# A change to a kernel

A Trainium2 kernel in Tile for eight cores. Each change is traced through the code before it is run; then its result is given, and at the end why.

## The inputs

From the reference program:

~~~python
kernel_name = 'mk_seq_postln_d1_jaxref_r4_92fd38'
_drawn_inputs = setup_float32
def setup_float32(seed: int=0):
    np.random.seed(seed)
    _w = jnp.asarray
    def _L0_attn_setup():
        import jax, jax.numpy as jnp
        import numpy as np
        EMBED_DIM = 256
        PROJ_DIM = 64
        key = jax.random.key(0)
        kx, kq, kk = jax.random.split(key, 3)
        x = jax.random.normal(kx, (8, 1024, EMBED_DIM), dtype=jnp.float32)
        scale = 1.0 / PROJ_DIM ** 0.5
        q_proj = jax.random.normal(kq, (EMBED_DIM, PROJ_DIM), dtype=jnp.float32) * scale
        k_proj = jax.random.normal(kk, (EMBED_DIM, PROJ_DIM), dtype=jnp.float32) * scale
        return {'x': x, 'q_proj': q_proj, 'k_proj': k_proj}
    _L0_attn_in = _L0_attn_setup()
    def _L0_ffn_setup():
        import jax, jax.numpy as jnp
        import numpy as np
        B, S, D, H, E, F, K = (2, 256, 256, 16, 8, 1024, 2)
        EPS = 1e-05
        def _layernorm(x, g, b):
            mu = jnp.mean(x, axis=-1, keepdims=True)
            var = jnp.mean(jnp.square(x - mu), axis=-1, keepdims=True)
            return (x - mu) * jax.lax.rsqrt(var + EPS) * g + b
        key = jax.random.key(0)
        ks = jax.random.split(key, 12)
        w = lambda k, shape: jax.random.normal(k, shape, dtype=jnp.float32) * 0.02
        return {'x': jax.random.normal(ks[0], (B, S, D), dtype=jnp.float32), 'ln1_g': jnp.ones((D,), jnp.float32), 'ln1_b': jnp.zeros((D,), jnp.float32), 'ln2_g': jnp.ones((D,), jnp.float32), 'ln2_b': jnp.zeros((D,), jnp.float32), 'Wq': w(ks[1], (D, D)), 'Wk': w(ks[2], (D, D)), 'Wv': w(ks[3], (D, D)), 'Wo': w(ks[4], (D, D)), 'Wg': w(ks[5], (D, E)), 'W1': w(ks[6], (E, D, F)), 'b1': jnp.zeros((E, F), jnp.float32), 'W2': w(ks[7], (E, F, D)), 'b2': jnp.zeros((E, D), jnp.float32)}
    _L0_ffn_in = _L0_ffn_setup()
    _d = {'L0_attn_x': _L0_attn_in['x'], 'L0_attn_q_proj': _L0_attn_in['q_proj'], 'L0_attn_k_proj': _L0_attn_in['k_proj'], 'L0_ffn_ln1_g': _L0_ffn_in['ln1_g'], 'L0_ffn_ln1_b': _L0_ffn_in['ln1_b'], 'L0_ffn_ln2_g': _L0_ffn_in['ln2_g'], 'L0_ffn_ln2_b': _L0_ffn_in['ln2_b'], 'L0_ffn_Wq': _L0_ffn_in['Wq'], 'L0_ffn_Wk': _L0_ffn_in['Wk'], 'L0_ffn_Wv': _L0_ffn_in['Wv'], 'L0_ffn_Wo': _L0_ffn_in['Wo'], 'L0_ffn_Wg': _L0_ffn_in['Wg'], 'L0_ffn_W1': _L0_ffn_in['W1'], 'L0_ffn_b1': _L0_ffn_in['b1'], 'L0_ffn_W2': _L0_ffn_in['W2'], 'L0_ffn_b2': _L0_ffn_in['b2']}
    _x0 = _d['L0_attn_x']
    _d['L0_attn_x'] = jax.random.normal(jax.random.fold_in(jax.random.key(0), 1), (1, 4096, 256), dtype=_x0.dtype)
    del _x0
    return _d
def setup_float32(seed=0):
    import zlib
    import numpy as np
    out = dict(_drawn_inputs(seed))
    spreads = {'L0_ffn_ln1_g': (1.0, 0.6),
     'L0_ffn_ln1_b': (0.0, 0.8),
     'L0_ffn_ln2_g': (1.0, 0.6),
     'L0_ffn_ln2_b': (0.0, 0.409),
     'L0_ffn_b1': (0.0, 0.618),
     'L0_ffn_b2': (0.0, 0.1)}
    factors = {'L0_ffn_Wq': 8.0, 'L0_ffn_Wk': 8.0}
    for name, (base, spread) in spreads.items():
        noise = np.random.default_rng([zlib.crc32(name.encode()), seed]).standard_normal(out[name].shape)
        drawn = base * np.exp(spread * noise) if base else spread * noise
        out[name] = jnp.asarray(drawn.astype(out[name].dtype))
    for name, factor in factors.items():
        out[name] = (out[name] * factor).astype(out[name].dtype)
    return out
def setup_inputs():
    return {k: jnp.asarray(v).astype(jnp.bfloat16) for k, v in setup_float32(0).items()}
~~~

## The kernel

This version passes the check below.

~~~python
import concourse.bass as bass
import concourse.tile as tile
from concourse import mybir
from concourse.masks import make_identity
BF = mybir.dt.bfloat16
F32 = mybir.dt.float32
U32 = mybir.dt.uint32
ACT = mybir.ActivationFunctionType
ALU = mybir.AluOpType
AX = mybir.AxisListType
GROUPS = [list(range(8))]
EPS = 1e-5
NB = 4
NE = 8
def input_shard_spec():
    return {"L0_attn_x": (None, ("core_a", "core_b", "hbm"), None)}
def kernel(tc, ins, outs):
    nc = tc.nc
    out = outs[0]
    x = ins["L0_attn_x"]
    from contextlib import ExitStack
    with ExitStack() as es:
        const = es.enter_context(tc.sbuf_pool(name="const", bufs=1))
        work = es.enter_context(tc.sbuf_pool(name="work", bufs=2))
        one = es.enter_context(tc.sbuf_pool(name="one", bufs=1))
        pro_cm = tc.sbuf_pool(name="pro", bufs=1)
        pro = pro_cm.__enter__()
        pacc = es.enter_context(tc.psum_pool(name="pacc", bufs=1))
        pms = es.enter_context(tc.psum_pool(name="pms", bufs=1))
        psc_cm = tc.psum_pool(name="psc", bufs=2)
        psc = psc_cm.__enter__()
        nc.scalar.preload_act_table_set("natural_log_exp_and_others")
        def score_tile(shape, dt=F32):
            return psc.tile(shape, dt, name="score", tag="score", padded_shape=None) if False else psc.tile(shape, dt, name="score", tag="score")
        def misc_tile(shape, dt=F32):
            return pms.tile(shape, dt, name="misc", tag="misc")
        ident = const.tile([128, 128], BF, name="ident")
        make_identity(nc, ident[:])
        xs = pro.tile([128, 4, 256], BF, name="xs")
        nc.sync.dma_start(out=xs[:], in_=x[0, :, :].rearrange("(p t) d -> p t d", t=4))
        wqk = pro.tile([128, 2, 2, 64], BF, name="wqk")
        nc.sync.dma_start(out=wqk[:, 0], in_=ins["L0_attn_k_proj"][:, :].rearrange("(c p) e -> p c e", p=128))
        nc.sync.dma_start(out=wqk[:, 1], in_=ins["L0_attn_q_proj"][:, :].rearrange("(c p) e -> p c e", p=128))
        wraw = pro.tile([128, 2, 2, 256], BF, name="wraw")
        nc.scalar.dma_start(out=wraw[:, 0], in_=ins["L0_ffn_Wq"][:, :].rearrange("(c p) e -> p c e", p=128))
        nc.scalar.dma_start(out=wraw[:, 1], in_=ins["L0_ffn_Wk"][:, :].rearrange("(c p) e -> p c e", p=128))
        rows = const.tile([72, 128], BF, name="rows")
        nc.sync.dma_start(out=rows[0:64, :], in_=ins["L0_ffn_b1"][:, :].rearrange("e (c p) -> (e c) p", p=128))
        for n, nm in enumerate(["ln1_g", "ln1_b", "ln2_g", "ln2_b"]):
            nc.sync.dma_start(out=rows[64 + 2 * n : 66 + 2 * n, :], in_=ins["L0_ffn_" + nm][:].rearrange("(c p) -> c p", p=128))
        wv = const.tile([128, 2, 256], BF, name="wv")
        nc.sync.dma_start(out=wv[:], in_=ins["L0_ffn_Wv"][:, :].rearrange("(c p) e -> p c e", p=128))
        wo = const.tile([128, 4, 256], BF, name="wo")
        nc.gpsimd.memset(wo[:], 0.0)
        for j in range(4):
            nc.sync.dma_start(
                out=wo[32 * j : 32 * j + 16, :, :], in_=ins["L0_ffn_Wo"][:, :].rearrange("(g j e) d -> j e g d", g=4, j=4)[j]
            )
        wg = const.tile([128, 2, 8], BF, name="wg")
        nc.sync.dma_start(out=wg[:], in_=ins["L0_ffn_Wg"][:, :].rearrange("(c p) e -> p c e", p=128))
        b2 = const.tile([8, 256], BF, name="b2")
        nc.sync.dma_start(out=b2[:], in_=ins["L0_ffn_b2"][:, :])
        w1 = const.tile([128, 8, 2, 1024], BF, name="w1")
        w2 = const.tile([128, 8, 8, 256], BF, name="w2")
        bones = const.tile([128, 4, 32], BF, name="bones")
        nc.vector.memset(bones[:], 0.0)
        for j in range(4):
            nc.vector.memset(bones[32 * j : 32 * j + 32, j, 16:17], 1.0)
        selc = const.tile([128, 4], BF, name="selc")
        for j in range(4):
            nc.vector.tensor_copy(selc[:, j : j + 1], ident[:, 32 * j + 16 : 32 * j + 17])
        onesc = const.tile([128, 1], BF, name="onesc")
        nc.vector.memset(onesc[:], 1.0)
        eps2 = const.tile([128, 1], F32, name="eps2")
        nc.vector.memset(eps2[:], EPS * EPS)
        epsb = const.tile([128, 1], F32, name="epsb")
        nc.vector.memset(epsb[:], EPS)
        kpad = const.tile([128, 2, 2, 4, 4, 32], BF, name="kpad")
        nc.vector.memset(kpad[:], 0.0)
        iota8 = const.tile([128, 8], F32, name="iota8")
        for e in range(NE):
            nc.vector.memset(iota8[:, e : e + 1], float(e))
        order = tc.manual_schedule(engines={mybir.EngineType.PE, mybir.EngineType.Activation})
        order.__enter__()
        def warm(n):
            p = misc_tile([128, 512])
            for _ in range(n):
                nc.tensor.matmul(p[:], lhsT=ident[:], rhs=kpad[:, 0, 0].rearrange("p g j e -> p (g j e)"), start=True, stop=True)
        xT = pro.tile([128, 2, 4, 128], BF, name="xT", tag="xT")
        for c in range(2):
            pt = score_tile([128, 4, 128], BF)
            for t in range(4):
                nc.tensor.transpose(pt[:, t, :], xs[:, t, c * 128 : c * 128 + 128], ident[:])
            if c == 0:
                nc.vector.tensor_copy(xT[:, 0], pt[:])
            else:
                nc.scalar.copy(xT[:, 1], pt[:])
        pk = misc_tile([128, 4, 64])
        for t in range(4):
            for c in range(2):
                nc.tensor.matmul(pk[:, t, :], lhsT=xT[:, c, t, :], rhs=wqk[:, 0, c, :], start=c == 0, stop=c == 1)
        kp = pro.tile([128, 4, 64], BF, name="kp", tag="kp")
        nc.scalar.activation(kp[:], pk[:], ACT.Exp)
        pq = score_tile([64, 512])
        for c in range(2):
            nc.tensor.matmul(pq[:], lhsT=wqk[:, 1, c, :], rhs=xT[:, c].rearrange("p t k -> p (t k)"), start=c == 0, stop=c == 1)
        pkv = score_tile([64, 256])
        for t in range(4):
            nc.tensor.matmul(pkv[:], lhsT=kp[:, t, :], rhs=xs[:, t, :], start=t == 0, stop=t == 3)
        kvp = pro.tile([64, 256], BF, name="kvp")
        nc.vector.tensor_copy(kvp[:], pkv[:])
        kva = pro.tile([64, 8, 256], BF, name="kva")
        with tc.collective(replica_groups=GROUPS, shared_outs=[kva[:]], sems=1) as cc:
            cc.remote_dma_broadcast_einops(kva[:], kvp[:], remote_sem=cc.sems[0], repeat="R p f -> S p R f")
            cc.wait_inc(cc.sems[0], 16, acquire=[kva[:]])
        qp = pro.tile([64, 512], BF, name="qp")
        nc.scalar.activation(qp[:], pq[:], ACT.Exp)
        for n in range(2):
            nc.vector.tensor_copy(
                kpad[:, n, :, :, :, 0:16], wraw[:, n].rearrange("p c (g j e) -> p c g j e", g=4, j=4)
            )
        vecs = const.tile([128, 72], F32, name="vecs")
        pv = misc_tile([128, 72], BF)
        nc.tensor.transpose(pv[:], rows[:], ident[0:72, 0:72])
        nc.vector.tensor_copy(vecs[:], pv[:])
        b1v = vecs[:, 0:64]
        pcm = misc_tile([128, 4])
        nc.tensor.matmul(pcm[:, 0:1], lhsT=bones[:].rearrange("p a b -> p (a b)"), rhs=onesc[:], start=True, stop=True)
        cm = const.tile([128, 1], F32, name="cm")
        nc.vector.tensor_scalar(cm[:], pcm[:, 0:1], 1.0 / 32, None, op0=ALU.mult)
        ncm = const.tile([128, 1], F32, name="ncm")
        nc.vector.tensor_scalar(ncm[:], pcm[:, 0:1], -1.0 / 32, None, op0=ALU.mult)
        pz = misc_tile([128, 4])
        for t in range(4):
            nc.tensor.matmul(pz[:, t : t + 1], lhsT=qp[:, t * 128 : t * 128 + 128], rhs=onesc[0:64, :], start=True, stop=True, skip_group_check=True)
        zr = const.tile([128, 4], F32, name="zr")
        nc.vector.tensor_scalar(zr[:], pz[:], 1e-8, None, op0=ALU.add)
        nc.vector.reciprocal(zr[:], zr[:])
        pks = misc_tile([64, 256])
        for r in range(8):
            nc.tensor.matmul(pks[:], lhsT=ident[0:64, 0:64], rhs=kva[:, r, :], start=r == 0, stop=r == 7)
        kvs = pro.tile([64, 256], BF, name="kvs")
        nc.vector.tensor_copy(kvs[:], pks[:])
        y = const.tile([128, 4, 256], F32, name="y")
        mv = const.tile([128, 4, 2], F32, name="mv")
        r2 = const.tile([128, 4], F32, name="r2")
        nmr = const.tile([128, 4], F32, name="nmr")
        pns = []
        for u in range(2):
            pn = score_tile([128, 2, 256])
            pns.append(pn)
            for v in range(2):
                t = 2 * u + v
                nc.tensor.matmul(pn[:, v, :], lhsT=qp[:, t * 128 : t * 128 + 128], rhs=kvs[:], start=True, stop=True, skip_group_check=True)
        warm(7)
        hx = pro.tile([128, 4, 256], BF, name="hx")
        hT = const.tile([128, 2, 512], BF, name="hT")
        x1 = y
        for u in range(2):
            for t in (2 * u, 2 * u + 1):
                nc.vector.scalar_tensor_tensor(y[:, t, :], pns[u][:, t - 2 * u, :], zr[:, t : t + 1], xs[:, t, :], op0=ALU.mult, op1=ALU.add)
                st = work.tile([128, 6], F32, name="st")
                nc.vector.bn_stats(st[:], y[:, t, :])
                nc.vector.bn_aggr(mv[:, t, :], st[:])
            sl = slice(2 * u, 2 * u + 2)
            nc.scalar.activation(r2[:, sl], mv[:, sl, 1], ACT.Ln, scale=1.0 + EPS, bias=eps2[:])
            nc.scalar.activation(r2[:, sl], r2[:, sl], ACT.Exp, scale=-0.5)
            if u == 0:
                nc.vector.scalar_tensor_tensor(nmr[:, sl], mv[:, sl, 0], -1.0, r2[:, sl], op0=ALU.mult, op1=ALU.mult)
            for t in (2 * u, 2 * u + 1):
                if u == 0:
                    nc.scalar.activation(hx[:, t, :], y[:, t, :], ACT.Identity, scale=r2[:, t : t + 1], bias=nmr[:, t : t + 1])
                else:
                    nc.vector.tensor_scalar(hx[:, t, :], y[:, t, :], mv[:, t, 0:1], r2[:, t : t + 1], op0=ALU.subtract, op1=ALU.mult)
        for u in range(2):
            ph = score_tile([128, 2, 2, 128], BF)
            for v in range(2):
                for c in range(2):
                    nc.tensor.transpose(ph[:, c, v, :], hx[:, 2 * u + v, c * 128 : c * 128 + 128], ident[:])
            for c in range(2):
                dst = hT[:, c, u * 256 : u * 256 + 256]
                src = ph[:, c].rearrange("p t k -> p (t k)")
                if u == 0:
                    nc.scalar.activation(dst, src, ACT.Identity, scale=vecs[:, 64 + c : 65 + c], bias=vecs[:, 66 + c : 67 + c])
                else:
                    nc.vector.tensor_scalar(dst, src, vecs[:, 64 + c : 65 + c], vecs[:, 66 + c : 67 + c], op0=ALU.mult, op1=ALU.add)
        hall = const.tile([128, 8, 2, 512], BF, name="hall")
        with tc.collective(replica_groups=GROUPS, shared_outs=[hall[:]], sems=1) as cc:
            cc.remote_dma_broadcast_einops(hall[:], hT[:], remote_sem=cc.sems[0], repeat="R p c f -> S p R c f")
            cc.wait_inc(cc.sems[0], 16, acquire=[hall[:]])
        def rstd(dst, var):
            nc.scalar.activation(dst, var, ACT.Ln, bias=epsb[:])
            nc.scalar.activation(dst, dst, ACT.Exp, scale=-0.5)
        KT = const.tile([128, 4, 4096], BF, name="KT")
        V = const.tile([128, 32, 16, 17], BF, name="V")
        nc.gpsimd.memset(V[:, :, :, 16:17], 1.0)
        QT = const.tile([128, 4, 512], BF, name="QT")
        bones2 = bones[:].rearrange("p a b -> p (a b)")
        pid = nc.tensor.partition_id()
        def own(c, o, n):
            return hT[:, c, o : o + n]
        def k_one(s, src, g):
            p = misc_tile([128, 512])
            for c in range(2):
                nc.tensor.matmul(p[:], lhsT=kpad[:, 1, c, g].rearrange("p j e -> p (j e)"), rhs=src(c, 0, 512), start=c == 0, stop=c == 1)
            nc.vector.tensor_scalar(KT[:, g, s * 512 : s * 512 + 512], p[:], cm[:], None, op0=ALU.add)
        def v_proj(s, src, tiles=None):
            for t2 in range(2):
                p = (tiles or misc_tile)([128, 2, 256])
                for u in range(2):
                    t = 2 * t2 + u
                    for c in range(2):
                        nc.tensor.matmul(p[:, u, :], lhsT=src(c, t * 128, 128), rhs=wv[:, c, :], start=c == 0, stop=c == 1)
                nc.vector.tensor_copy(
                    V[:, s * 4 + 2 * t2 : s * 4 + 2 * t2 + 2, :, 0:16], p[:].rearrange("p u (h e) -> p u h e", h=16)
                )
                yield
        def kv_other(s):
            slot = (pid + s) & 7
            def src(c, o, n):
                return hall[:, bass.ds(slot, 1), c, o : o + n].rearrange("p a f -> p (a f)")
            for g in range(4):
                k_one(s, src, g)
                yield
            yield from v_proj(s, src)
        I32 = mybir.dt.int32
        def half_bits(dst, src, scale=1.0):
            nc.vector.tensor_scalar(dst.bitcast(I32), src.bitcast(I32), 0.5, 532487669.0, op0=ALU.mult, op1=ALU.add)
        def q_mm(q, g):
            for c in range(2):
                nc.tensor.matmul(q, lhsT=kpad[:, 0, c, g].rearrange("p j e -> p (j e)"), rhs=hT[:, c, :], start=c == 0, stop=c == 1)
        def k_mm(p, g):
            for c in range(2):
                nc.tensor.matmul(p, lhsT=kpad[:, 1, c, g].rearrange("p j e -> p (j e)"), rhs=hT[:, c, :], start=c == 0, stop=c == 1)
        def v_mm(p, t2):
            for u in range(2):
                t = 2 * t2 + u
                for c in range(2):
                    nc.tensor.matmul(
                        p[:, u * 256 : u * 256 + 256], lhsT=hT[:, c, t * 128 : t * 128 + 128], rhs=wv[:, c, :],
                        start=c == 0, stop=c == 1, skip_group_check=True,
                    )
        def q_shift(g, sq, base, p2):
            nc.tensor.matmul(p2, lhsT=bones2, rhs=sq, start=True, stop=True)
            nq = one.tile([128, 512], F32, name="nq", tag="nq")
            half_bits(nq[:], p2)
            nc.vector.scalar_tensor_tensor(QT[:, g, :], nq[:], kap[:, g : g + 1], base, op0=ALU.mult, op1=ALU.add)
        def qk_own(g):
            k_one(0, own, g)
            yield
            q = misc_tile([128, 512])
            q_mm(q[:], g)
            nc.vector.tensor_copy(QT[:, g, :], q[:])
            sq = one.tile([128, 512], BF, name="sq", tag="sq")
            nc.vector.tensor_tensor(sq[:], QT[:, g, :], QT[:, g, :], op=ALU.mult)
            yield
            p2 = misc_tile([128, 512])
            q_shift(g, sq[:], QT[:, g, :], p2[:])
            yield
        pk64 = misc_tile([128, 4, 64])
        for g in range(4):
            for c in range(2):
                nc.tensor.matmul(
                    pk64[:, g, :], lhsT=kpad[:, 1, c, g].rearrange("p j e -> p (j e)"), rhs=hT[:, c, 0:64],
                    start=c == 0, stop=c == 1, skip_group_check=True,
                )
        sk64 = pro.tile([128, 4, 64], BF, name="sk64", tag="kp")
        nc.scalar.activation(sk64[:], pk64[:], ACT.Square)
        sa = score_tile([128, 3, 512])
        k_mm(sa[:, 0], 0)
        k_mm(sa[:, 1], 1)
        v_mm(sa[:, 2], 0)
        sb = score_tile([128, 3, 512])
        q_mm(sb[:, 0], 0)
        q_mm(sb[:, 1], 1)
        v_mm(sb[:, 2], 1)
        pkn = misc_tile([128, 4, 64])
        nc.tensor.matmul(pkn[:], lhsT=bones2, rhs=sk64[:], start=True, stop=True)
        kap = const.tile([128, 4], F32, name="kap")
        nc.vector.tensor_reduce(kap[:], pkn[:], axis=AX.X, op=ALU.add)
        half_bits(kap[:], kap[:])
        nc.vector.tensor_scalar(kap[:], kap[:], ncm[:], 2.75 / (1024.0**0.5), op0=ALU.mult, op1=ALU.mult)
        sqs = pro.tile([128, 2, 512], BF, name="sqs", tag="xT")
        for g in range(2):
            nc.scalar.activation(KT[:, g, 0:512], sa[:, g], ACT.Identity, bias=cm[:])
            nc.scalar.activation(sqs[:, g], sb[:, g], ACT.Square)
            q_shift(g, sqs[:, g], sb[:, g], (pacc.tile([128, 512], F32, name="acc", tag="acc") if g == 0 else misc_tile([128, 512]))[:])
        for t2, big in ((0, sa), (1, sb)):
            nc.scalar.copy(V[:, 2 * t2 : 2 * t2 + 2, :, 0:16], big[:, 2].rearrange("p (u h e) -> p u h e", u=2, h=16))
        nc.vector.tensor_copy(w1[0:1, :, 0, 0], hall[0:1, :, 0, 0])
        nc.vector.tensor_copy(w2[0:1, :, 0, 0], hall[0:1, :, 0, 0])
        for e in range(NE):
            nc.sync.dma_start(out=w1[:, e], in_=ins["L0_ffn_W1"][e].rearrange("(c p) f -> p c f", p=128))
        for e in range(NE):
            nc.sync.dma_start(out=w2[:, e], in_=ins["L0_ffn_W2"][e].rearrange("(c p) d -> p c d", p=128))
        r1 = const.tile([128, 4], F32, name="r1")
        def finish_x1():
            rstd(r1[:], mv[:, :, 1])
            for t in range(4):
                nc.vector.tensor_scalar(x1[:, t, :], y[:, t, :], mv[:, t, 0:1], r1[:, t : t + 1], op0=ALU.subtract, op1=ALU.mult)
            yield
        pro_cm.__exit__(None, None, None)
        ptp = es.enter_context(tc.sbuf_pool(name="ptp", bufs=4, reuse_waits="tile"))
        part = const.tile([128, 4, 512], F32, name="part")
        fin = const.tile([128, 4, 256], BF, name="fin")
        xx = const.tile([128, 4, 256], F32, name="xx")
        evs = [hall[:].rearrange("p r c f -> p (r c f)")[:, b * 2048 : b * 2048 + 2048].rearrange("p (r f) -> p r f", r=8) for b in range(NB)]
        acc = pacc.tile([128, 512], F32, name="acc", tag="acc")
        nc.vector.memset(acc[:], 0.0)
        state = {}
        tail = [False]
        spare = []
        def bank(shape, dt=F32):
            return (spare[0].tile(shape, dt, name="tb", tag="tb") if tail[0] else misc_tile(shape, dt))[:]
        def ln_stats(src):
            st = work.tile([128, 6], F32, name="st")
            nc.vector.bn_stats(st[:], src)
            m2 = work.tile([128, 2], F32, name="m2")
            nc.vector.bn_aggr(m2[:], st[:])
            return m2
        def ln_apply(dst, src, m2):
            rr = work.tile([128, 1], F32, name="rr")
            rstd(rr[:], m2[:, 1:2])
            nc.vector.tensor_scalar(dst, src, m2[:, 0:1], rr[:], op0=ALU.subtract, op1=ALU.mult)
        hp_ = {}
        def chain(b):
            cb = state[b]
            if not tail[0]:
                yield
            pl = bank([128, 16])
            for g in range(4):
                nc.tensor.matmul(pl[:, 4 * g : 4 * g + 4], lhsT=cb[:, g, :], rhs=selc[:], start=True, stop=True, skip_group_check=True)
            rl = work.tile([128, 16], F32, name="rl")
            nc.vector.reciprocal(rl[:], pl)
            rw = one.tile([128, 16, 32], BF, name="rw", tag="sq")
            nc.vector.tensor_copy(rw[:], rl[:].unsqueeze(2).to_broadcast([128, 16, 32]))
            yield
            pb = bank([128, 4, 128])
            for g in range(4):
                nc.tensor.matmul(
                    pb[:, g, :], lhsT=rw[:, 4 * g : 4 * g + 4, :].rearrange("p j e -> p (j e)"), rhs=ident[:], start=True, stop=True,
                    skip_group_check=True,
                )
            cT = work.tile([128, 512], BF, name="cT")
            nc.vector.tensor_tensor(cT[:].rearrange("p (g q) -> p g q", g=4), cb[:], pb, op=ALU.mult)
            yield
            po = bank([128, 256])
            for g in range(4):
                nc.tensor.matmul(po, lhsT=cT[:, g * 128 : g * 128 + 128], rhs=wo[:, g, :], start=g == 0, stop=g == 3)
            x2 = work.tile([128, 256], F32, name="x2")
            nc.vector.tensor_tensor(x2[:], po, x1[:, b, :], op=ALU.add)
            m2 = ln_stats(x2[:])
            yield
            mh = work.tile([128, 256], BF, name="mh")
            ln_apply(mh[:], x2[:], m2)
            yield
            pT = bank([128, 2, 128], BF)
            for c in range(2):
                nc.tensor.transpose(pT[:, c, :], mh[:, c * 128 : c * 128 + 128], ident[:])
            mT = work.tile([128, 2, 128], BF, name="mT")
            for c in range(2):
                nc.vector.tensor_scalar(mT[:, c, :], pT[:, c, :], vecs[:, 68 + c : 69 + c], vecs[:, 70 + c : 71 + c], op0=ALU.mult, op1=ALU.add)
            nc.vector.tensor_tensor(xx[:, b, :], x2[:], x1[:, b, :], op=ALU.add)
            state[b] = mT
            yield
            pr = bank([128, 8])
            for c in range(2):
                nc.tensor.matmul(pr, lhsT=mT[:, c, :], rhs=wg[:, c, :], start=c == 0, stop=c == 1)
            lg = work.tile([128, 8], F32, name="lg")
            nc.vector.tensor_copy(lg[:], pr)
            m8 = work.tile([128, 8], F32, name="m8")
            nc.vector.max(m8[:], lg[:])
            i8 = work.tile([128, 8], U32, name="i8")
            nc.vector.max_index(i8[:], m8[:], lg[:])
            fi = work.tile([128, 2], F32, name="fi")
            nc.vector.tensor_copy(fi[:], i8[:, 0:2])
            d2 = work.tile([128, 1], F32, name="d2")
            nc.vector.tensor_tensor(d2[:], m8[:, 1:2], m8[:, 0:1], op=ALU.subtract)
            yield
            e2 = work.tile([128, 1], F32, name="e2")
            nc.scalar.activation(e2[:], d2[:], ACT.Exp)
            route[b] = (fi, e2)
            yield
        route = {}
        def route_weights(b):
            fi, e2 = route[b]
            wt = work.tile([128, 2], F32, name="wt")
            nc.vector.tensor_scalar(wt[:, 0:1], e2[:], 1.0, None, op0=ALU.add)
            nc.vector.reciprocal(wt[:, 0:1], wt[:, 0:1])
            nc.vector.tensor_tensor(wt[:, 1:2], wt[:, 0:1], e2[:], op=ALU.mult)
            w8 = work.tile([128, 8], F32, name="w8")
            t8 = work.tile([128, 8], F32, name="t8")
            nc.vector.tensor_scalar(w8[:], iota8[:], fi[:, 0:1], wt[:, 0:1], op0=ALU.is_equal, op1=ALU.mult)
            nc.vector.tensor_scalar(t8[:], iota8[:], fi[:, 1:2], wt[:, 1:2], op0=ALU.is_equal, op1=ALU.mult)
            nc.vector.tensor_tensor(w8[:], w8[:], t8[:], op=ALU.add)
            w8b = work.tile([128, 8], BF, name="w8b")
            nc.vector.tensor_copy(w8b[:], w8[:])
            return w8, w8b
        def moe_a(b):
            mT = state[b]
            hp = one.tile([128, 64, 128], BF, name="hp")
            def gelu(o, n, src=None):
                dst = hp[:, o : o + n].rearrange("p f t -> p (f t)")
                nc.scalar.activation(dst, dst if src is None else src.rearrange("p f t -> p (f t)"), ACT.Gelu_apprx_tanh)
            late = []
            for k, o in enumerate(range(0, 64, 4)):
                direct = tail[0] and k % 2 == 1
                pu = bank([128, 4, 128])
                for u in range(4):
                    e, fc = divmod(o + u, 8)
                    for c in range(2):
                        nc.tensor.matmul(
                            pu[:, u, :], lhsT=w1[:, e, c, fc * 128 : fc * 128 + 128], rhs=mT[:, c, :], start=c == 0, stop=c == 1 and not direct,
                            skip_group_check=True,
                        )
                    if direct:
                        nc.tensor.matmul(
                            pu[:, u, :], lhsT=rows[0:64, :], rhs=ident[0:64, o + u : o + u + 1].to_broadcast([64, 128]),
                            start=False, stop=True, skip_group_check=True,
                        )
                if not direct:
                    nc.vector.tensor_tensor(
                        hp[:, o : o + 4, :], pu, b1v[:, o : o + 4].unsqueeze(2).to_broadcast([128, 4, 128]), op=ALU.add
                    )
                if tail[0]:
                    late.append((o, pu if direct else None))
                    if direct:
                        for lo, lp in late:
                            gelu(lo, 4, lp)
                        late = []
                if k == 4:
                    w8, w8b = route_weights(b)
                yield
            pw = bank([8, 128], BF)
            nc.tensor.transpose(pw, w8b[:], ident[:])
            wT = work.tile([8, 128], BF, name="wT")
            nc.vector.tensor_copy(wT[:], pw)
            state[b] = (w8, wT, hp)
            yield
        def moe_gelu(b):
            w8, wT, hp = state[b]
            if not tail[0]:
                for q in range(4):
                    sl = hp[:, 16 * q : 16 * q + 16].rearrange("p f t -> p (f t)")
                    nc.scalar.activation(sl, sl, ACT.Gelu_apprx_tanh)
            nc.scalar.preload_act_table_set("natural_log_exp_and_others")
        def moe_b(b):
            w8, wT, hp = state[b]
            pd = bank([128, 256])
            nc.tensor.matmul(pd, lhsT=wT[:], rhs=b2[:], start=True, stop=True)
            mo = work.tile([128, 256], F32, name="mo")
            nc.vector.tensor_tensor(mo[:], pd, xx[:, b, :], op=ALU.add)
            yield
            for e in range(NE):
                pd = bank([128, 256])
                for fc in range(8):
                    nc.tensor.matmul(pd, lhsT=hp[:, e * 8 + fc, :], rhs=w2[:, e, fc, :], start=fc == 0, stop=fc == 7)
                    if fc == 3:
                        yield
                nc.vector.scalar_tensor_tensor(mo[:], pd, w8[:, e : e + 1], mo[:], op0=ALU.mult, op1=ALU.add)
                yield
            m2 = ln_stats(mo[:])
            if not tail[0]:
                yield
            ln_apply(fin[:, b, :], mo[:], m2)
            gather(b)
            yield
        def gather(b):
            every = evs[b]
            with tc.collective(replica_groups=GROUPS, shared_outs=[every], sems=1) as cc:
                cc.remote_dma_broadcast_einops(every, fin[:, b, :], remote_sem=cc.sems[0], repeat="R p f -> S p R f")
                cc.wait_inc(cc.sems[0], 16, acquire=[every])
            nc.sync.dma_start(out=out[0].rearrange("(r p t) d -> t p r d", r=8, t=4)[b], in_=every)
        def run(gen, n=None):
            k = 0
            for _ in gen:
                k += 1
                if n is not None and k >= n:
                    return False
            return True
        units0 = [(0, g, kt, j) for g in range(4) for kt in range(4) for j in range(4)]
        units1 = [(1, b, kt, j) for b in range(NB) for kt in range(4, 32) for j in range(4)]
        chunks = [us[i : i + 3] for us in (units0, units1) for i in range(0, len(us), 3)]
        pend = []
        done = []
        filler = []
        kvgen = [None] + [kv_other(s) for s in range(1, 8)]
        kvdone = [True] + [False] * 7
        def need_kv(s):
            if not kvdone[s]:
                run(kvgen[s])
                kvdone[s] = True
        started = set()
        def emit_av(us, PT):
            ph_, b = us[0][1][0:2]
            last = us[-1][1][2:4] == (3 if ph_ == 0 else 31, 3)
            def av(i, kt, j, hd, o, n):
                key = (ph_, b, j)
                nc.tensor.matmul(
                    acc[32 * j : 32 * j + 17, o : o + n],
                    lhsT=V[:, kt, hd, :],
                    rhs=PT[:, i * 512 + o : i * 512 + o + n],
                    start=key not in started,
                    stop=False,
                    skip_group_check=True,
                    tile_position=(0, 32 * j),
                )
                started.add(key)
            if ph_ == 0:
                for i, (_, _, kt, j) in us:
                    av(i, kt, j, 4 * b + j, 0, 512)
                if last:
                    nc.vector.tensor_copy(part[:, b, :], acc[:])
            else:
                for g in range(4):
                    for i, (_, _, kt, j) in us:
                        av(i, kt, j, 4 * g + j, g * 128, 128)
                if last:
                    cb = work.tile([128, 4, 128], BF, name="cb")
                    nc.vector.tensor_tensor(
                        cb[:], acc[:].rearrange("p (g q) -> p g q", g=4), part[:, :, b * 128 : b * 128 + 128], op=ALU.add
                    )
                    state[b] = cb
                    done.append(b)
            return last
        qkq = [qk_own(2), qk_own(3), finish_x1()]
        burst = 0
        def fill():
            nonlocal burst
            if not filler:
                return
            kind, g_ = filler[0]
            if side and len(filler) <= 3:
                return
            if kind == "f":
                moe_gelu(g_)
                filler.pop(0)
                burst = 2
            elif run(g_, 1):
                filler.pop(0)
        def kv_step():
            for s in range(1, 8):
                if not kvdone[s]:
                    kvdone[s] = run(kvgen[s], 1)
                    return
        side = []
        for ci, ch in enumerate(chunks):
            for (ph_, b, kt, j) in ch:
                if ph_ == 1:
                    need_kv(kt // 4)
                elif b > 1:
                    while len(qkq) > 3 - b + 1:
                        run(qkq.pop(0))
            ps = score_tile([128, 1536])
            if ch[0][0] == 0:
                for i, (_, g, kt, j) in enumerate(ch):
                    nc.tensor.matmul(
                        ps[:, i * 512 : i * 512 + 512],
                        lhsT=KT[32 * j : 32 * j + 32, g, kt * 128 : kt * 128 + 128],
                        rhs=QT[32 * j : 32 * j + 32, g, :],
                        start=True,
                        stop=True,
                        tile_position=(32 * j, 0),
                    )
            else:
                for g in range(4):
                    for i, (_, b, kt, j) in enumerate(ch):
                        nc.tensor.matmul(
                            ps[:, i * 512 + g * 128 : i * 512 + g * 128 + 128],
                            lhsT=KT[32 * j : 32 * j + 32, g, kt * 128 : kt * 128 + 128],
                            rhs=QT[32 * j : 32 * j + 32, g, b * 128 : b * 128 + 128],
                            start=True,
                            stop=True,
                            tile_position=(32 * j, 0),
                        )
            n = 512 * len(ch)
            PT = ptp.tile([128, 1536], BF, name="PT")
            nc.scalar.activation(PT[:, 0:n], ps[:, 0:n], ACT.Exp, scale=0.25)
            subs = []
            for i, u in enumerate(ch):
                if subs and subs[-1][-1][1][0:2] == u[0:2]:
                    subs[-1].append((i, u))
                else:
                    subs.append([(i, u)])
            pend.append([(us, PT) for us in subs])
            stop = False
            while len(pend) > 2 and not stop:
                stop = emit_av(*pend[0].pop(0))
                if not pend[0]:
                    pend.pop(0)
            while done:
                b = done.pop(0)
                side.append(chain(b))
                filler += [("g", moe_a(b)), ("f", b), ("g", moe_b(b))]
            if qkq:
                if run(qkq[0], 1):
                    qkq.pop(0)
            elif not all(kvdone):
                kv_step()
            elif burst:
                burst -= 1
                if burst == 0:
                    for _ in range(8):
                        fill()
            else:
                if side and run(side[0], 1):
                    side.pop(0)
                fill()
        while pend:
            for sub in pend.pop(0):
                emit_av(*sub)
        for kind, g_ in filler:
            if kind == "f":
                moe_gelu(g_)
            else:
                run(g_)
        psc_cm.__exit__(None, None, None)
        tail[0] = True
        spare.append(es.enter_context(tc.psum_pool(name="ptl", bufs=6)))
        while done:
            b = done.pop(0)
            for _ in chain(b):
                warm(4)
            run(moe_a(b))
            moe_gelu(b)
            run(moe_b(b))
        order.__exit__(None, None, None)
~~~

## The check

Each version is built for the chip and then run in the instruction-level simulator with its race detector on. The run must end, and the outputs must be finite and agree with the reference within bounds. A version can fail by a data race, a semaphore race, a deadlock, NaN or inf, wrong values, a read of memory that it has not written, or a refusal by the build. The simulator fills memory that was never written with NaN and refuses most reads of bytes that still belong to an earlier tile. Tile gives a tile its slot at its first write; tiles of one tag take their slots in the order in which the code first writes them, while other ready work may be reordered; a deadlock over slots is found when the kernel is built.

## Change 1, to the kernel above

~~~diff
--- before.py
+++ after.py
@@ -12,6 +12,8 @@
 EPS = 1e-5
 NB = 4
 NE = 8
+SUM_LO = 1e-28
+SUM_HI = 1e30
 def input_shard_spec():
     return {"L0_attn_x": (None, ("core_a", "core_b", "hbm"), None)}
 def kernel(tc, ins, outs):
@@ -31,7 +33,8 @@
         psc = psc_cm.__enter__()
         nc.scalar.preload_act_table_set("natural_log_exp_and_others")
         def score_tile(shape, dt=F32):
-            return psc.tile(shape, dt, name="score", tag="score", padded_shape=None) if False else psc.tile(shape, dt, name="score", tag="score")
+            return (ptl[0] if ptl else psc).tile(shape, dt, name="score", tag="score")
+        ptl = []
         def misc_tile(shape, dt=F32):
             return pms.tile(shape, dt, name="misc", tag="misc")
         ident = const.tile([128, 128], BF, name="ident")
@@ -44,7 +47,8 @@
         wraw = pro.tile([128, 2, 2, 256], BF, name="wraw")
         nc.scalar.dma_start(out=wraw[:, 0], in_=ins["L0_ffn_Wq"][:, :].rearrange("(c p) e -> p c e", p=128))
         nc.scalar.dma_start(out=wraw[:, 1], in_=ins["L0_ffn_Wk"][:, :].rearrange("(c p) e -> p c e", p=128))
-        rows = const.tile([72, 128], BF, name="rows")
+        rows = const.tile([128, 128], BF, name="rows")
+        nc.vector.memset(rows[64:128, :], 0.0)
         nc.sync.dma_start(out=rows[0:64, :], in_=ins["L0_ffn_b1"][:, :].rearrange("e (c p) -> (e c) p", p=128))
         for n, nm in enumerate(["ln1_g", "ln1_b", "ln2_g", "ln2_b"]):
             nc.sync.dma_start(out=rows[64 + 2 * n : 66 + 2 * n, :], in_=ins["L0_ffn_" + nm][:].rearrange("(c p) -> c p", p=128))
@@ -121,7 +125,7 @@
             )
         vecs = const.tile([128, 72], F32, name="vecs")
         pv = misc_tile([128, 72], BF)
-        nc.tensor.transpose(pv[:], rows[:], ident[0:72, 0:72])
+        nc.tensor.transpose(pv[:], rows[0:72, :], ident[0:72, 0:72])
         nc.vector.tensor_copy(vecs[:], pv[:])
         b1v = vecs[:, 0:64]
         pcm = misc_tile([128, 4])
@@ -301,6 +305,7 @@
             yield
         pro_cm.__exit__(None, None, None)
         ptp = es.enter_context(tc.sbuf_pool(name="ptp", bufs=4, reuse_waits="tile"))
+        fb = es.enter_context(tc.sbuf_pool(name="fb", bufs=1))
         part = const.tile([128, 4, 512], F32, name="part")
         fin = const.tile([128, 4, 256], BF, name="fin")
         xx = const.tile([128, 4, 256], F32, name="xx")
@@ -309,9 +314,8 @@
         nc.vector.memset(acc[:], 0.0)
         state = {}
         tail = [False]
-        spare = []
         def bank(shape, dt=F32):
-            return (spare[0].tile(shape, dt, name="tb", tag="tb") if tail[0] else misc_tile(shape, dt))[:]
+            return (score_tile(shape, dt) if tail[0] else misc_tile(shape, dt))[:]
         def ln_stats(src):
             st = work.tile([128, 6], F32, name="st")
             nc.vector.bn_stats(st[:], src)
@@ -323,8 +327,81 @@
             rstd(rr[:], m2[:, 1:2])
             nc.vector.tensor_scalar(dst, src, m2[:, 0:1], rr[:], op0=ALU.subtract, op1=ALU.mult)
         hp_ = {}
-        def chain(b):
-            cb = state[b]
+        bad = const.tile([1, NB], I32, name="bad")
+        def one_row(cb, j, sl):
+            nc.vector.memset(cb[:], 0.0)
+            nc.vector.tensor_copy(cb[32 * j : 32 * j + 32], QT[32 * j : 32 * j + 32, :, sl])
+        def shift_to_max(b, cb):
+            sl = slice(b * 128, b * 128 + 128)
+            pq = score_tile([128, 4, 128])
+            for g in range(4):
+                for c in range(2):
+                    nc.tensor.matmul(
+                        pq[:, g, :], lhsT=kpad[:, 0, c, g].rearrange("p j e -> p (j e)"), rhs=hT[:, c, sl],
+                        start=c == 0, stop=c == 1, skip_group_check=True,
+                    )
+            nc.vector.tensor_copy(QT[:, :, sl], pq[:])
+            mx = work.tile([128, 16], F32, name="mx", tag="ok")
+            nc.vector.memset(mx[:], -3.0e38)
+            for j in range(4):
+                one_row(cb, j, sl)
+                with tc.For_i(0, 8, 1) as seg:
+                    for g in range(4):
+                        hd = 4 * g + j
+                        ps = score_tile([128, 512])
+                        nc.tensor.matmul(ps[:], lhsT=cb[:, g, :], rhs=KT[:, g, bass.ds(seg * 512, 512)], start=True, stop=True)
+                        t1 = work.tile([128, 1], F32, name="t1", tag="okc")
+                        nc.vector.tensor_reduce(t1[:], ps[:], axis=AX.X, op=ALU.max)
+                        nc.vector.tensor_tensor(mx[:, hd : hd + 1], mx[:, hd : hd + 1], t1[:], op=ALU.max)
+            nm = fb.tile([128, 4, 4, 32], BF, name="nm", tag="p")
+            nc.vector.memset(nm[:], 0.0)
+            nc.vector.tensor_scalar(nm[:, :, :, 16], mx[:].rearrange("p (g j) -> p g j", g=4), -1.0, None, op0=ALU.mult)
+            pt = score_tile([128, 4, 128], BF)
+            for g in range(4):
+                nc.tensor.transpose(pt[:, g, :], nm[:, g].rearrange("p j e -> p (j e)"), ident[:])
+            nc.vector.tensor_tensor(QT[:, :, sl], QT[:, :, sl], pt[:], op=ALU.add)
+        def attend_again(b, cb):
+            shift_to_max(b, cb)
+            sl = slice(b * 128, b * 128 + 128)
+            tot = fb.tile([128, 4, 128], F32, name="tot", tag="a")
+            nc.vector.memset(tot[:], 0.0)
+            for j in (3, 2, 1, 0):
+                one_row(cb, j, sl)
+                with tc.For_i(0, 32, 1) as kt:
+                    ps = score_tile([128, 512])
+                    for g in range(4):
+                        nc.tensor.matmul(
+                            ps[:, g * 128 : g * 128 + 128], lhsT=KT[:, g, bass.ds(kt * 128, 128)],
+                            rhs=cb[:, g, :], start=True, stop=True, skip_group_check=True,
+                        )
+                    P = fb.tile([128, 512], BF, name="P", tag="p")
+                    nc.scalar.activation(P[:], ps[:], ACT.Exp, scale=0.25)
+                    po = score_tile([128, 4, 128])
+                    for g in range(4):
+                        nc.tensor.matmul(
+                            po[0:17, g, :], lhsT=V[:, bass.ds(kt, 1), 4 * g + j, :].rearrange("p a e -> p (a e)"),
+                            rhs=P[:, g * 128 : g * 128 + 128], start=True, stop=True, skip_group_check=True,
+                        )
+                    nc.vector.tensor_tensor(tot[0:17], tot[0:17], po[0:17], op=ALU.add)
+                if j:
+                    nc.vector.tensor_copy(tot[32 * j : 32 * j + 17], tot[0:17])
+                    nc.vector.memset(tot[0:17], 0.0)
+            nc.vector.tensor_copy(cb[:], tot[:])
+        def norm_again(cb, rw):
+            pl = score_tile([128, 16])
+            for g in range(4):
+                nc.tensor.matmul(pl[:, 4 * g : 4 * g + 4], lhsT=cb[:, g, :], rhs=selc[:], start=True, stop=True, skip_group_check=True)
+            rl = work.tile([128, 16], F32, name="rl")
+            nc.vector.reciprocal(rl[:], pl[:])
+            nc.vector.tensor_copy(rw[:], rl[:].unsqueeze(2).to_broadcast([128, 16, 32]))
+        def guard(b, rw):
+            v = nc.values_load(bad[0:1, b : b + 1], min_val=0, max_val=1)
+            with tc.If(v > 0):
+                attend_again(b, cbs[b])
+                norm_again(cbs[b], rw)
+        cbs = {}
+        def chain(b, redo=False):
+            cb = cbs[b]
             if not tail[0]:
                 yield
             pl = bank([128, 16])
@@ -334,7 +411,24 @@
             nc.vector.reciprocal(rl[:], pl)
             rw = one.tile([128, 16, 32], BF, name="rw", tag="sq")
             nc.vector.tensor_copy(rw[:], rl[:].unsqueeze(2).to_broadcast([128, 16, 32]))
-            yield
+            if not redo:
+                ok = work.tile([128, 16], F32, name="ok", tag="ok")
+                nc.vector.tensor_scalar(ok[:], pl, SUM_LO, None, op0=ALU.is_ge)
+                nc.vector.scalar_tensor_tensor(ok[:], pl, SUM_HI, ok[:], op0=ALU.is_le, op1=ALU.mult)
+                okc = work.tile([128, 1], F32, name="okc", tag="okc")
+                nc.vector.tensor_reduce(okc[:], ok[:], axis=AX.X, op=ALU.add)
+                okb = work.tile([128, 1], BF, name="okb")
+                nc.vector.tensor_copy(okb[:], okc[:])
+            yield
+            if not redo:
+                pf = bank([1, 1])
+                nc.tensor.matmul(pf, lhsT=okb[:], rhs=onesc[:], start=True, stop=True)
+                nc.vector.tensor_scalar(bad[:, b : b + 1], pf, 2047.5, None, op0=ALU.is_lt)
+                if not tail[0]:
+                    yield
+                    yield
+                    guard(b, rw)
+                    yield
             pb = bank([128, 4, 128])
             for g in range(4):
                 nc.tensor.matmul(
@@ -404,7 +498,7 @@
                 nc.scalar.activation(dst, dst if src is None else src.rearrange("p f t -> p (f t)"), ACT.Gelu_apprx_tanh)
             late = []
             for k, o in enumerate(range(0, 64, 4)):
-                direct = tail[0] and k % 2 == 1
+                direct = tail[0] and k % 3 == 2
                 pu = bank([128, 4, 128])
                 for u in range(4):
                     e, fc = divmod(o + u, 8)
@@ -415,7 +509,7 @@
                         )
                     if direct:
                         nc.tensor.matmul(
-                            pu[:, u, :], lhsT=rows[0:64, :], rhs=ident[0:64, o + u : o + u + 1].to_broadcast([64, 128]),
+                            pu[:, u, :], lhsT=rows[:], rhs=ident[:, o + u : o + u + 1].to_broadcast([128, 128]),
                             start=False, stop=True, skip_group_check=True,
                         )
                 if not direct:
@@ -424,7 +518,7 @@
                     )
                 if tail[0]:
                     late.append((o, pu if direct else None))
-                    if direct:
+                    if len(late) > 1 or k == 15:
                         for lo, lp in late:
                             gelu(lo, 4, lp)
                         late = []
@@ -463,7 +557,8 @@
             if not tail[0]:
                 yield
             ln_apply(fin[:, b, :], mo[:], m2)
-            gather(b)
+            if not tail[0]:
+                gather(b)
             yield
         def gather(b):
             every = evs[b]
@@ -520,7 +615,7 @@
                     nc.vector.tensor_tensor(
                         cb[:], acc[:].rearrange("p (g q) -> p g q", g=4), part[:, :, b * 128 : b * 128 + 128], op=ALU.add
                     )
-                    state[b] = cb
+                    cbs[b] = cb
                     done.append(b)
             return last
         qkq = [qk_own(2), qk_own(3), finish_x1()]
@@ -616,12 +711,20 @@
                 run(g_)
         psc_cm.__exit__(None, None, None)
         tail[0] = True
-        spare.append(es.enter_context(tc.psum_pool(name="ptl", bufs=6)))
-        while done:
-            b = done.pop(0)
-            for _ in chain(b):
+        ptl.append(es.enter_context(tc.psum_pool(name="ptl", bufs=6)))
+        b = done.pop(0)
+        for k, _ in enumerate(chain(b)):
+            if k < 4:
                 warm(4)
+        run(moe_a(b))
+        moe_gelu(b)
+        run(moe_b(b))
+        v = nc.values_load(bad[0:1, b : b + 1], min_val=0, max_val=1)
+        with tc.If(v > 0):
+            attend_again(b, cbs[b])
+            run(chain(b, True))
             run(moe_a(b))
             moe_gelu(b)
             run(moe_b(b))
         order.__exit__(None, None, None)
+        gather(b)
~~~

### Trace

1. Hunks in order.
- `SUM_LO`, `SUM_HI` are new constants.
- `score_tile` picks `ptl[0]` once that list is filled.
- `rows` grows to 128 partitions, with a memset of 64:128. The `pv` transpose takes `rows[0:72, :]`.
- New pool `fb` has tags `p` and `a`. `spare` is gone, and `bank` in the tail uses tag `score`.
- New are `bad`, `one_row`, `shift_to_max`, `attend_again`, `norm_again`, `guard` and `cbs`.
- `chain` gets a range test, a count in PSUM and three more yields outside the tail.
- `direct` becomes `k % 3 == 2`, and gelus are flushed in pairs.
- The last `gather` moves behind `order.__exit__`. The tail gets a `tc.If` that repeats its work.

2. `rows`. The memset writes partitions 64..127, and the four DMAs then write 64..71 of the same tile, so Tile orders the overlapping writes. The b1 DMA covers 0..63. The direct matmul contracts 128 rows against `ident[:, o + u : o + u + 1]` with o+u at most 63. It therefore selects a b1 row, and rows 64..127 are finite values multiplied by zero. K is 128 on both operands. No NaN enters, because 72..127 hold zeros.

3. Space in SBUF, per partition, with small tiles rounded to 32 B.
- `const`: w1, w2 and KT 98304; V 17408; hall 16384; part 8192; kpad, y, QT and xx 16384; hT, wo and fin 6144; wv 1024; ident, rows and bones 768; b2 512; vecs 288; fifteen small ones including `bad` 480. Sum 165888.
- `one`: nq 2048, sq 1024, hp 16384, together 19456.
- `work`, one slot: four tiles of 1024, two of 512, wT 256, rl 64, thirteen small ones 416, and new `ok` 64, `okc` 32, `okb` 32. That is 5984, twice 11968.
- `pro`: 2048+512+2048+2048+512+512+4096+1024+512+2048 = 15360. Its successors are `ptp` 4×3072 = 12288 plus `fb` 1024+2048 = 3072, also 15360.
- Total 212672 B, against 208 KiB = 212992 B, which the Trainium skill gives on its SBUF page as roughly what is usable. It fits, narrowly. `fb` exactly fills what `pro` leaves, so the peak grows only by 288 B.

4. PSUM. During the main loop it holds acc 1, misc 1 and score 2×3, which is eight banks. After `psc_cm.__exit__`, `ptl` takes six one-bank slots. Every `bank` shape fits 2 KiB; the largest is [128,4,128] F32 at exactly 2048 B. `ptl` is filled before the tail's first `bank`, and no call falls between the exit and the append.

5. Does the range test compute legally? `pl` is PSUM, and `scalar_tensor_tensor` has one PSUM and one SBUF input, within the PSUM page's limit of one PSUM tensor input. Each partition counts 16, exact in BF16. The matmul of [128,1] by [128,1] gives 2048 in F32. `is_lt` 2047.5 gives 0 when all are good, stored as int32. Only `bad[:, b : b + 1]` is written and then loaded, so every loaded word has a writer. `I32` is bound earlier in the function than `bad`.

6. Does the guard fire on these inputs? Logits have a spread near 18 per typical query, and the shift subtracts 2.75 spreads. A best key at about 3.5 spreads leaves sums near e^14, and a mean offset of the keys may move this by some tens in the exponent. The limits are e^-64 and e^69. The `If` bodies should be skipped, yet they must still build.

7. Operands inside the bodies.
- `KT[:, g, bass.ds(...)]` as moving operand and `V[:, bass.ds(kt, 1), ...]` as stationary have dynamic offsets in the free dimensions only.
- `cb` is zeroed outside quadrant j, so the K=128 product keeps one head. KT is written on all 128 rows, as `k_one` and the first two Identity copies cover them.
- `cm` is 32/32 = 1 at row 32j+16. `nm[:, :, :, 16]` transposed lands on that row of QT, so the added value is -max.
- `tot[32 * j : 32 * j + 17]` starts on a quadrant and has a single input.
- `po[0:17, g, :]` comes from one-shot groups with `start=True` each, in disjoint columns. A later clear affects bits and not data, and nothing accumulates afterwards.
Shapes agree: V's slice is [128,17], P's [128,128], the output [17,128].

8. Could slots deadlock? `nm` and `P` share `p` with one slot. The transposes read `nm` before `P` is first written, so its release precedes. `mx` shares `ok`, and `t1` shares `okc`, with two slots each, and `ok`/`okc` are consumed before the guard. `rw` has one slot, and `norm_again` writes into the existing `rw` without asking for another. `cb` has two slots: `cbs[b]` is last used by `cT` or by the guard. cb(2)'s chain starts about 37 chunks before the end, and cb(3) may take cb(1)'s slot by then.

9. Pacing. `chain` outside the tail now yields 11 times, up from 8. Each b has 112 units×4/3/4, about 37 chunks. Does `side` empty before the closing `for kind, g_ in filler`? Even with `burst` taking a couple of chunks, 11 steps end in time, so `state[2]` holds mT. `if side and len(filler) <= 3: return` keeps `moe_a` behind its chain. The extra yields do let `pu` tiles enter the single misc slot between `pl` and `pf`, but `pl`'s readers (`rl`, both range ops) are all emitted before that yield. Nothing waits backward.

10. Pairs of gelus in the tail. k=0,1 flush at k=1; k=2 is direct and flushes with 3; k=14 is direct and flushes with 15. All 16 groups are covered. At most one direct `pu` is held while the next is produced, with six slots. Non-direct groups run in place after the bias add. A direct group has `stop` on the bias matmul.

11. The tail and the last gather. The first pass fills `fin[:, 3, :]` and skips `gather` because `tail[0]` is true. The `If` may overwrite it. `gather(b)` after both reads fin, a tracked tile, and covers b=3 once on every core, so the 16 increments are expected as before. Keeping it outside the `If` means no core can skip a collective its peers await. The guards come in the same program order on all cores, and a sender's gather depends only on earlier work, which gives no cross-core cycle.

12. ACT tables: `moe_gelu` ends with the preload of the exp/ln set, before the guards of b=1 and b=2 and before the tail `If`; before the guard of b=0 no Gelu has run. Inside, the Gelu run is again followed by that preload.

13. Weighing. No place leads to a failure. The riskiest new access is the conditional rewrite of `cbs[b]` and `rw` inside `tc.If`, with `tc.For_i` under a manual order. The condition is closed at run time by `pf` reaching 2048, and at build time by complete tile dependencies. Remaining doubt lies in the narrow margin and in builder handling of loops inside the ordered region. The forecast is a pass.

Verdict before the run: it passes the check (chance of passing: 72 in 100).

### Result

The version deadlocked.

~~~text
concourse.bass_interp.DeadlockException: Deadlock detected!
Tile misc_3534 (needed by I-3535, InstMatmult from kernel.py::409) is waiting for a slot of tag 'misc' (without tag= or offset=, a tile's tag is its name) of pool 'pms' (bufs=1); all of that tag's slots are held by misc_3498.
If the tiles on a line above must be live at the same time, raise bufs= for their tag or give some of them another tag.
Core 0, ins I-3536, InstMatmult from kernel.py::409 deadlocked waiting for instruction I-3535, InstMatmult from kernel.py::409 to start in instruction I-3536
Core 0, ins I-3537, InstMatmult from kernel.py::409 deadlocked waiting for instruction I-3536, InstMatmult from kernel.py::409 to start in instruction I-3537
Core 0, ins I-3540, InstReciprocal from kernel.py::411 deadlocked waiting for instruction I-3536, InstMatmult from kernel.py::409 to complete in instruction I-3540
Core 0, ins I-3540, InstReciprocal from kernel.py::411 deadlocked waiting for instruction I-3538, InstMatmult from kernel.py::409 to complete in instruction I-3540
Core 0, ins I-3540, InstReciprocal from kernel.py::411 deadlocked waiting for instruction I-3537, InstMatmult 
~~~

## Trying a fix

The message has `pl` of `chain` (misc_3534) waiting for the one `misc` slot, held by misc_3498. `moe_b` yields at `if fc == 3:` with `pd` half summed. By count, chain(0) ends three chunks later through its three new yields. At phase-1 chunk 76 (from 0), chain(1) takes its first yield and `moe_b(0)` makes four matmuls of expert 6. Next come ps, 12 matmuls, PT, Exp and 16 AV matmuls, so 3498 + 36 = 3534. PE is in manual order, so the other four `pd` matmuls stay behind `pl`. Before the change, expert 7 had just ended at chunk 76. Step 9's "Nothing waits backward" fails. If no misc tile stays unfinished over a yield, PE's order cannot trap the slot; dropping that yield ensures this at every pacing, whereas moving a chain yield only shifts the coincidence.

~~~diff
--- before.py
+++ after.py
@@ -550,6 +550,4 @@
                 for fc in range(8):
                     nc.tensor.matmul(pd, lhsT=hp[:, e * 8 + fc, :], rhs=w2[:, e, fc, :], start=fc == 0, stop=fc == 7)
-                    if fc == 3:
-                        yield
                 nc.vector.scalar_tensor_tensor(mo[:], pd, w8[:, e : e + 1], mo[:], op0=ALU.mult, op1=ALU.add)
                 yield
~~~

Every `misc` tile now has its last matmul and reader emitted before its generator yields, so PE order cannot trap the slot. `moe_b` needs eight fewer steps: `moe_b(0)` ends near chunk 74, `moe_b(1)` near 111 and `moe_b(2)` near 148 of 150, each before the next chain or the drain. SBUF and PSUM totals stay. The remaining risk is what the deadlock hid: the loops inside `tc.If`, the loaded flag and the tail's rewrites. A pass is likelier. Chance of passing: 77 in 100.

The patched version passed the check.

The run confirms that without the yield inside the eight `pd` matmuls the deadlock is gone; the patched version was not run on a chip. It cures the fault: no `misc` tile stays open across a yield. It gives up the score matmuls that were emitted between the halves of an expert's sum; the range test and redo paths stay. A pass does not show that the `tc.If` arms were taken.

## Why change 1 failed

The rule comes from the code and the message: all that an engine kept in program order does to a one-slot tile has to be emitted before that engine's first write, from another generator, to the next tile of the slot. Only the pacing protected these lines before: with 8 chain yields, `moe_b` had just closed a group when `chain` asked.

The build stops while the instructions are being ordered, so no program exists and nothing reaches a chip.

The trace in hindsight. Step 9 went wrong: "The extra yields do let `pu` tiles enter the single misc slot between `pl` and `pf`" and "Nothing waits backward". It asked only whether tiles taken by `chain` were finished at a yield, not whether the other generator's tile was. It also named the wrong tile: `moe_a(0)` ends before `chain(1)` starts, so what meets `chain` in the `misc` slot is `moe_b`'s `pd`. Outside the tail `moe_a` closes each `pu` before yielding.

Step 8, the slot check, covered only SBUF tags and left out `misc`. Step 9 also counted 11 steps where 11 yields need 12 calls, and tested only that `side` empties before the end. Running the two generators by hand over one period of about 37 chunks would have shown `moe_b` call 14 left half done just before `pl`; the old 8 yields put call 17 there.

Step 3's conclusion that the tiles fit is borne out in so far as the patched version builds. Step 13's "No place leads to a failure" falls with step 9, and its doubt about building loops in the ordered region was misplaced.

To carry over. When a change adds yields to one of two generators that share a one-slot tag on an engine with a fixed order, recount the interleaving and check that neither generator is resumed to take the slot while the other is paused with accesses to its tile on that engine still to be emitted.
